# A change to a kernel

A Trainium2 kernel in raw Bass. Each change is traced through the code before it is run; then its result is given, and at the end why.

## The inputs

From the reference program:

~~~python
kernel_name = 'mk_seq_preln_d2_jaxref_r8_7530a3'
~~~

The reference program's inputs, by name, type and shape:

~~~text
L0_attn_h: float32 [4, 1024, 128]
L0_attn_Wqvk: float32 [128, 384]
L0_attn_Wo: float32 [128, 128]
L0_ffn_router_w: float32 [128, 8]
L0_ffn_gate_proj: float32 [8, 128, 352]
L0_ffn_up_proj: float32 [8, 128, 352]
L0_ffn_down_proj: float32 [8, 352, 128]
L1_attn_w_q: float32 [128, 128]
L1_attn_w_k: float32 [128, 32]
L1_attn_w_v: float32 [128, 32]
L1_attn_w_o: float32 [128, 128]
L1_attn_g: float32 [128]
L1_ffn_W1: float32 [128, 512]
L1_ffn_b1: float32 [512]
L1_ffn_quantum_phases: float32 [512]
L1_ffn_quantum_weights_real: float32 [512]
L1_ffn_quantum_weights_imag: float32 [512]
L1_ffn_W2: float32 [512, 128]
L1_ffn_b2: float32 [128]
~~~

## The kernel

This version passes the check below. Parts that the changes do not touch are left out, as marked.

~~~python
from contextlib import ExitStack
import numpy as np
import concourse.bass as bass
from concourse import mybir
F32 = mybir.dt.float32
I32 = mybir.dt.int32
BF16 = mybir.dt.bfloat16
ALU = mybir.AluOpType
ACT = mybir.ActivationFunctionType
AX = mybir.AxisListType.X
P = 128
B, S, D = 4, 1024, 128
H, HD, KV = 16, 8, 4
T = B * S // P
GT = 4
NG = T // GT
GW = GT * P
# ... lines 18 to 24 left out
ROW = D + 2
# ... lines 26 to 31 left out
LN_EPS = 1e-5
# ... lines 33 to 36 left out
SPL = 3
# ... lines 38 to 47 left out
TWO_ONES = float(np.uint32(0x3F803F80).view(np.float32))
AT_ONE = 1
class Chain:
    def __init__(self, eng, sem, own_wait=False):
        self.eng, self.sem, self.start, self.n, self.own_wait = eng, sem, 0, 0, own_wait
    def done(self, ins):
        self.n += 1
        ins.then_inc(self.sem, 1)
        self.eng.wait_ge(self.sem, self.start + self.n)
        if self.own_wait:
            self.eng.nop(nofuse=True)
# ... lines 59 to 157 left out
def build(nc, h_in, Wqvk, Wo0, router_w, gate_proj, up_proj, down_proj, w_q, w_k, w_v, w_o, g_rms,
# ... lines 159 to 166 left out
    with ExitStack() as ctx:
        def sb(name, shape, dt=F32):
            return ctx.enter_context(nc.sbuf_tensor(name, shape, dt))
        def sem(name):
            return ctx.enter_context(nc.semaphore(name))
        x = sb("x", [P, T, D])
        attn = sb("attn", [P, T, D])
# ... lines 174 to 180 left out
        negmax = sb("negmax", [P, SPL, 32], BF16)
        negrest = sb("negrest", [P, 32])
        negmaxT = sb("negmaxT", [SPL * 32, P], BF16)
        rden = sb("rden", [P, 4, 4])
        spare = Q[:, :, :, :].rearrange("p s j n -> p (s j n)").bitcast(F32)
        hT_all = spare[:, 0:B * S]
# ... lines 187 to 193 left out
        rows = sb("rows", [P, 2, 2, GT, ROW])
        rows_flat = rows[:, :, :, :, :].rearrange("p a c t w -> p (a c t w)")
# ... lines 196 to 198 left out
        act1 = spare[:, B * S:B * S + FC * GW].rearrange("p (c n) -> p c n", c=FC)
        spare_k = K[:, :, :, :].rearrange("p s j n -> p (s j n)").bitcast(F32)
        hid, arg, turns = (spare_k[:, n * FC * GW:(n + 1) * FC * GW].rearrange("p (c n) -> p c n", c=FC)
# ... lines 202 to 224 left out
        BT = T // B
        stats_b = sb("stats_b", [P, BT, 6])
        mv_all = sb("mv_all", [P, T, 2])
        rstd_all = sb("rstd_all", [P, T])
        rtmp_b = sb("rtmp_b", [P, T])
        power_b = sb("power_b", [P, T // B])
# ... lines 231 to 239 left out
        tokens2 = rows_flat[:, 0:GW].rearrange("p (t d) -> p t d", t=GT)
        hT = sb("hT", [P, GW])
        aT = sb("aT", [P, GW])
        qk32 = probs[:, 0:2, :]
# ... lines 244 to 249 stand in the diff
        shifted = sb("shifted", [P, 2, GT, E])
        exped = sb("exped", [P, 2, GT, E])
        mine = sb("mine", [P, 2, 2, GT, E])
        picked = sb("picked", [P, GU, GT, E], BF16)
# ... lines 254 to 259 left out
        mv_r = sb("mv_r", [P, NG, GT, 2])
        rtmp_r = sb("rtmp_r", [P, NG, GT])
        rstd_r = sb("rstd_r", [P, NG, GT])
# ... lines 263 to 294 left out
        y = rows_flat[:, 2 * GT * ROW:2 * GT * ROW + GW].rearrange("p (t d) -> p t d", t=GT)
        ps = ctx.enter_context(nc.psum_tensor("ps", [P, 8, 512], F32))
# ... lines 297 to 307 left out
        x_in = [sem(f"x_in{b}") for b in range(B)]
        wqvk_in, w_in = sem("wqvk_in"), sem("w_in")
        consts, k_ones = sem("consts"), sem("k_ones")
        rstd_first = sem("rstd_first")
        vec, pool_own = sem("vector_own"), sem("gpsimd_own")
        names = ("normed", "turned", "h_ready", "stats_ready", "rstd_ready", "q_out", "k_out", "v_out",
                 "qk_sb", "v_taken", "hi_done", "rest_done", "mid_done", "split_done", "scores", "max_done",
                 "negmax_ready", "negmaxT_psum", "negmaxT_ready", "negmax_rows", "scoresT", "exp_done", "pv_done",
                 "o_copied", "o_turned", "attn_done")
        from_one = ("rstd_ready", "qk_sb", "v_taken", "rest_done", "split_done", "o_copied", "o_turned",
                    "attn_done")
        s = [{n: sem(f"{n}{l}") for n in names} for l in range(2)]
        for l in range(2):
            s[l]["parts_written"] = [sem(f"parts_written{l}_{half}") for half in range(2)]
        loaded = [[sem(f"loaded{l}_{k}") for k in range(SLOTS)] for l in range(2)]
        pre = {n: sem("pre_" + n) for n in
               ("turned", "copied", "small", "small_read", "stats", "rstd", "normed", "exped", "picked", "indexed",
                "tables")}
        scattered = [[sem(f"scattered{v}_{choice}") for choice in range(2)] for v in range(GU)]
        ex = {n: sem("ex_" + n) for n in
              ("turned", "h_ready", "gate", "up", "silu", "mul", "act_turned", "act_ready", "down", "y_ready", "target", "padded")}
        tile_in = [sem(f"tile_in{k}") for k in range(TS)]
        tile_out = [sem(f"tile_out{k}") for k in range(YS)]
        y_loaded = [sem(f"y_loaded{par}") for par in range(2)]
        y_taken, filled = sem("y_taken"), sem("filled")
        ff = {n: sem("ff_" + n) for n in
              ("attn_staged", "a_turned", "a_ready", "wo_out", "added", "stats", "rstd", "normed", "turned", "h_ready",
               "hidden", "arg", "hid", "turns", "reduced", "sine", "mixed", "relu", "y_out", "y_ready", "stored")}
        theta = {n: sem("theta_" + n) for n in ("reduced", "sines")}
        weights = [
# ... lines 338 to 348 left out
        def ones_rows(a, b):
            return K[64:96, a:b, :, :].rearrange("p s j n -> p (s j n)").bitcast(F32)
        def apart(eng):
            eng.nop(nofuse=True)
        def rows_sent(eng, u, choice):
            eng.wait_ge(scattered[u % GU][choice], 16 * GT * (u // GU + 1))
        @block.sync
        def _(sp):
            for b in range(B):
                tiles = slice(b * BT, (b + 1) * BT)
# ... lines 359 to 364 stand in the diff
                k = n % TS
                if t == 0:
                    sp.wait_ge(pre["tables"], g + 1)
                    sp.wait_ge(s[0]["o_turned"], 2 * (NQ - 3) + AT_ONE)
                    for v in range(GU):
                        for choice in range(2):
                            sp.wait_ge(scattered[v][choice], 16 * GT * (g + 1))
                if n >= TS:
                    sp.wait_ge(ex["turned"], n - TS + 1)
                    sp.wait_ge(ex["y_ready"], n - TS + 1)
                    sp.wait_ge(ex["target"], n - TS + 1)
                row = sp.value_load(row_of[0:1, g, t:t + 1], min_val=0, max_val=(E + 1) * CAP - P)
                sp.dma_start(x_tile[:, k, :], dispatch[g][bass.ds(row, P), :]).then_inc(tile_in[k], 16)
            def load_back(u):
                par = u % 2
                if u % GU == 0:
                    last = TILES * (u // GU + 1)
                    for k in range(YS):
                        sp.wait_ge(tile_out[k], 16 * len(range(k, last, YS)))
                if u >= 2:
                    sp.wait_ge(y_taken, u - 1)
                tokens_of = returned.rearrange("(t p k) d -> p t k d", p=P, k=2)
                sp.dma_start(y_in[:, par, :, :, :], tokens_of[:, u * GT:(u + 1) * GT, :, :]).then_inc(y_loaded[par], 16)
            for l in range(2):
                sl = s[l]
                def load(b, q):
                    for a in range(SPL):
                        heads = q_parts[l][a, :, bass.ts(b, S)].rearrange("(h i) n -> i h n", i=HD)
                        heads = heads[:, 4 * q:4 * q + 4, :] if l == 0 else heads[:, q:H:KV, :]
                        for r in range(SPL):
                            row = (a * SPL + r) * HD
                            sp.dma_start(Q[row:row + HD, q, :, :], heads).then_inc(loaded[l][q], 16)
                            keys = k_parts[l][r, :, bass.ts(b, S)].rearrange("(h i) n -> i h n", i=HD)
                            keys = keys[:, 4 * q:4 * q + 4, :] if l == 0 else keys[:, q:q + 1, :]
                            sp.dma_start(K[row:row + HD, q, 0:keys.shape[1], :], keys).then_inc(loaded[l][q], 16)
                    w = (HD + 1) * (4 if l == 0 else 1)
                    sp.dma_start(V[:, q, :, 0:w], v1[:, bass.ts(b, 8), w * q:w * q + w]).then_inc(loaded[l][q], 16)
                def negmax_rows(q, g):
                    sp.wait_ge(sl["negmaxT_ready"], g + 1)
                    sp.dma_start(Q[CROSS:KROWS, q, :, :].rearrange("c j (i n) -> c (j i) n", n=P),
                                 negmaxT[:, :]).then_inc(sl["negmax_rows"], 16)
                sp.wait_ge(k_ones, 2)
                sp.wait_ge(sl["v_taken"], 2 + AT_ONE)
                for half in range(2):
                    sp.wait_ge(sl["parts_written"][half], 32)
                for q in range(2):
                    load(0, q)
                sp.wait_ge(sl["v_taken"], NG + AT_ONE)
                for half in range(2):
                    sp.wait_ge(sl["parts_written"][half], 32 * (NG // 2))
                load(0, 2)
                negmax_rows(0, 0)
                def batch(b, final):
                    for q in range(4):
                        g = 4 * b + q
                        if q == 0 or not final:
                            sp.wait_ge(sl["o_turned"], 2 * g + AT_ONE)
# ... lines 422 to 424 left out
                for b in range(B - 1):
                    batch(b, False)
                batch(B - 1, True)
                if l == 0:
# ... lines 429 to 433 left out
                    for u in range(len(BACK), NG):
                        load_back(u)
            for u in range(NG):
                sp.wait_ge(ff["y_ready"], u + 1 + AT_ONE)
                sp.dma_start(out_dram[:, bass.ts(u, GT), :], y[:, :, :]).then_inc(ff["stored"], 16)
            sp.wait_ge(ff["stored"], 16 * NG + AT_ONE)
# ... lines 440 to 445 stand in the diff
            own.done(pool.memset(power[:, :], -0.5))
            own.done(pool.memset(power_b[:, :], -0.5))
            for m in (ident, identb):
                pool.affine_select(out=m[:, :], in_=m[:, :], compare_op=ALU.not_equal, fill=1.0, base=0,
                                   pattern=[[-1, P]], channel_multiplier=1).then_inc(consts, 1)
            pool.affine_select(out=causal[:, :], in_=causal[:, :], compare_op=ALU.is_ge, fill=MASKED, base=0,
# ... lines 452 to 457 stand in the diff
            own.done(pool.memset(upto[:, :, :], 0.0))
            own.done(pool.affine_select(out=tri[:, :], in_=tri[:, :], compare_op=ALU.is_ge, fill=1.0, base=0,
                                        pattern=[[-1, P]], channel_multiplier=1))
            own.done(pool.affine_select(out=upto[:, :, :], in_=upto[:, :, :], compare_op=ALU.is_ge, fill=1.0, base=-1,
# ... lines 462 to 467 left out
            pool.sem_inc(consts, 1)
            def inverse(ready, done, u, tmp=rtmp[:, :], var=mv[:, :, 1], to=rstd[:, :]):
                pool.wait_ge(ready, u + 1)
                apart(pool)
                own.done(pool.tensor_scalar(tmp, var, LN_EPS, 1.0, ALU.add, ALU.mult))
                pool.tensor_tensor(to, tmp, power[:, :], ALU.pow).then_inc(done, 1)
            def scatter_rows(u, n):
# ... lines 475 to 478 left out
                apart(pool)
                to = bass.IndirectOffsetOnAxis(ap=index[:, v, n // GT, n % GT:n % GT + 1], axis=0)
                pool.indirect_dma_start(dispatch[u // GU][:, :], to, rows[:, u % 2, n // GT, n % GT, :], None)\
# ... lines 482 to 484 left out
            def second_copy(u):
# ... lines 486 to 488 left out
                apart(pool)
                own.done(pool.tensor_scalar(rows[:, u % 2, 1, :, 0:D], rows[:, u % 2, 0, :, 0:D], 1.0, 0.0, ALU.mult, ALU.add))
                for choice in range(2):
                    own.done(pool.iota(rows[:, u % 2, choice, :, D].bitcast(I32), pattern=[[2 * P, GT]],
# ... lines 493 to 499 left out
            def scatter_tile(n):
                k = n % YS
                pool.wait_ge(ex["y_ready"], n + 1)
                pool.wait_ge(ex["target"], n + 1)
                apart(pool)
# ... lines 505 to 518 stand in the diff
                var = mv1[:, :, 1]
                own.done(pool.tensor_scalar(rtmp1[:, :], var, LN_EPS, 1.0, ALU.add, ALU.mult))
                own.done(pool.tensor_tensor(rms[:, :], rtmp1[:, :], power[:, :], ALU.pow))
                own.done(pool.tensor_tensor(rtmp1[:, :], var, rms[:, :], ALU.mult))
                own.done(pool.tensor_tensor(rtmp1[:, :], rtmp1[:, :], rms[:, :], ALU.mult))
                own.done(pool.tensor_scalar(rtmp1[:, :], rtmp1[:, :], RMS_EPS, 1.0, ALU.add, ALU.mult))
                own.done(pool.tensor_tensor(rtmp1[:, :], rtmp1[:, :], power[:, :], ALU.pow))
                own.done(pool.tensor_tensor(rstd_all[:, bass.ts(u, GT)], rms[:, :], rtmp1[:, :], ALU.mult))
                pool.sem_inc(s[1]["rstd_ready"], 1)
            def write_parts(l):
                sl = s[l]
                rows_k = P if l == 0 else KV * HD
                for v in range(NG // 2):
                    for half in range(2):
                        u = 2 * v + half
                        if l == 1 and len(TAKE) + u < NG:
# ... lines 535 to 546 stand in the diff
            fills = (E + 1) * CAP // (FILL * P)
            for g in range(NGRP):
                for c in range(fills):
                    pool.wait_ge(s[0]["attn_done"], (g * fills + c) * 7 // 8 + 1 + AT_ONE)
                    place_of = dispatch[g][c * FILL * P:(c + 1) * FILL * P, :].rearrange("(p r) w -> p (r w)", p=P)
# ... lines 552 to 561 left out
            pool.wait_ge(s[0]["o_turned"], 2 * (NQ - 2) + AT_ONE)
            apart(pool)
            own.done(pool.memset(acts[:, :, F0:F0P], 0.0))
            pool.sem_inc(ex["padded"], 1)
# ... lines 566 to 576 left out
            def turn_counts(u, c):
                pool.wait_ge(ff["arg"], FC * u + c + 1 + AT_ONE)
                apart(pool)
                own.done(pool.tensor_scalar(turns[:, c, :], arg[:, c, :], 1.0, ROUND, ALU.mult, ALU.add))
                pool.tensor_scalar(turns[:, c, :], turns[:, c, :], -ROUND, 1.0,
                                   ALU.add, ALU.mult).then_inc(ff["turns"], 1)
            def add_b2(u):
                pool.wait_ge(ff["stored"], 16 * u + AT_ONE)
                pool.tensor_tensor(y[:, :, :], x[:, bass.ts(u, GT), :],
                                   b2r[:, :].unsqueeze(1).broadcast_to([P, GT, D]), ALU.add)\
# ... lines 587 to 598 left out
            for v in range(NG - 3):
                feed_forward(v + 1)
            feed_forward(NG - 2, more=False)
            feed_forward(NG - 1, following=False, more=False)
            feed_forward(NG, now=False, following=False, more=False)
        @block.tensor
        def _(pe):
            def turn(src, bank, done):
                for k in range(GT):
                    last = pe.transpose(ps[:, bank, k * P:(k + 1) * P], src[:, k, :], ident[:, :])
                last.then_inc(done, 1)
            def project(l):
# ... lines 611 to 620 left out
                def projected(u, half):
                    h, bank = (hT, aT)[half], 4 * half
                    pe.wait_ge(sl["h_ready"], u + 1)
                    if not isinstance(u, int) or u >= 2:
                        pe.wait_ge(read, 2 * u - 2 + AT_ONE)
                        pe.wait_ge(sl["v_taken"], u - 1 + AT_ONE)
# ... lines 627 to 643 left out
                pe.wait_ge(read, 2 * NG - 2 + AT_ONE)
                pe.wait_ge(sl["v_taken"], NG - 1 + AT_ONE)
            def attention(l):
                sl, hd = s[l], LAYERS[l]
                G, nB = hd.G, 4 * hd.G
                rows = HD + 1
# ... lines 650 to 665 left out
                def borrowed(k, g):
                    for kind, h in hd.readers[k]:
                        if kind == "ON":
                            pe.wait_ge(sl["attn_done"], 2 * g + h + 1 + AT_ONE)
                        else:
                            pe.wait_ge(sl["negmaxT_ready"], g + 2)
                def free(k, g):
# ... lines 673 to 691 left out
                def pv(g, q, m):
                    h, t = hd.groups[m]
                    c = hd.cols(m)
                    if t == 0:
                        pe.wait_ge(sl["o_copied"], 2 * g + h + AT_ONE)
# ... lines 697 to 710 left out
                def out_turn(g, h, bank):
                    pe.wait_ge(sl["o_copied"], 2 * g + h + 1 + AT_ONE)
# ... lines 713 to 728 left out
                def batch(b, final):
                    for q in range(4):
# ... lines 731 to 733 left out
                        for ev in hd.events:
                            if ev[0] == "B":
                                pass_b(g, q, ev[1], ev[2])
                            elif ev[0] == "A":
                                k = ev[1]
                                if k == 0:
                                    for kind, h in hd.readers[32]:
                                        assert kind == "ON"
                                        pe.wait_ge(sl["attn_done"], 2 * g + h - 1 + AT_ONE)
# ... lines 743 to 760 left out
                            elif ev[0] == "MT" and more_1:
                                free(ev[2], g)
                                pe.wait_ge(sl["attn_done"], 2 * g + ev[3] + AT_ONE)
                                negmax_turn(g + 1, turn_bank(ev[2]))
                            elif ev[0] == "OT":
                                free(ev[2], g)
                                pe.wait_ge(sl["attn_done"], 2 * g + ev[1] + AT_ONE)
                                pe.wait_ge(sl["negmaxT_ready"], g + 1 + (ev[3] if more_1 else 0))
                                out_turn(g, ev[1], turn_bank(ev[2]))
                pe.wait_ge(sl["rest_done"] if l == 0 else sl["qk_sb"], 2 * NG + AT_ONE)
                pe.wait_ge(sl["v_taken"], NG + AT_ONE)
# ... lines 772 to 774 left out
                pe.wait_ge(sl["attn_done"], 2 * NQ + AT_ONE)
# ... lines 776 to 780 left out
            def route(g, step):
                first, second = ((1, 3), (6, 7))[g]
                for kind, u in ROUTE["tensor"][g].get(step, ()):
                    if kind in ("T1", "T2"):
                        pe.wait_ge(pre["copied"], TURNS[kind, u])
                        if kind == "T1":
                            pe.wait_ge(s[0]["attn_done"], 2 * 4 * (u // 2 + 1) + AT_ONE)
# ... lines 788 to 901 left out
            def ff_hidden(u, c):
                if c == 0:
                    pe.wait_ge(ff["h_ready"], u + 1)
                if not isinstance(u, int) or u > 0:
                    pe.wait_ge(ff["hid"], FC * u + c + 1 - FC)
                pe.matmul(ps[:, 2 + c, :], w1[:, c * P:(c + 1) * P], hT_all[:, bass.ts(u, GW)],
                          start=True, stop=True).then_inc(ff["hidden"], 1)
            def ff_out(u, c):
                pe.wait_ge(ff["relu"], FC * u + c + 1)
                if c == 0:
                    pe.wait_ge(ff["y_ready"], u + AT_ONE)
# ... lines 913 to 916 left out
            def feed_forward(u, before=True, now=True, following=True, more=True):
# ... lines 918 to 930 left out
                if now:
                    ff_hidden(u, 3)
                if before:
                    ff_out(u - 1, 2)
# ... lines 935 to 943 stand in the diff
            project(1)
            attention(1)
            feed_forward(0, before=False)
            for v in range(NG - 3):
                feed_forward(v + 1)
            feed_forward(NG - 2, more=False)
            feed_forward(NG - 1, following=False, more=False)
            feed_forward(NG, now=False, following=False, more=False)
# ... lines 952 to 959 stand in the diff
                sl = s[l]
                nh = H if l == 0 else KV
                rows = (P, P if l == 0 else KV * HD)
                def input_of(u, half):
                    h = (hT, aT)[half]
                    act.wait_ge(sl["turned"], u + 1)
                    if not isinstance(u, int) or u >= 2:
                        act.wait_ge(sl["v_out"], u - 1)
                    if l == 0:
                        act.activation(h[:, :], ps[:, 4 * half, :], ACT.Copy).then_inc(sl["h_ready"], 1)
                    else:
                        act.activation(h[:, :], ps[:, 4 * half, :], ACT.Copy, scale=gcol[:, 0:1])\
# ... lines 972 to 979 stand in the diff
                            act.wait_ge(sl[("q_out", "k_out")[n]], u + 1)
                            src = ps[0:r, 4 * half + 1 + n, :]
# ... lines 982 to 988 stand in the diff
                                   ps[:, 4 * half + 3, 0:GT * nh * HD].rearrange("p (t h i) -> p t h i", t=GT, i=HD),
                                   ACT.Copy).then_inc(sl["v_taken"], 1)
# ... lines 991 to 997 stand in the diff
                for half in range(2):
                    input_of(half, half)
                if l == 1:
                    for k in range(YS):
# ... lines 1002 to 1004 left out
                for v in range(NG // 2 - 2):
                    for half in range(2):
                        body(v + 1, half, True)
                for half in range(2):
                    body(NG // 2 - 1, half, False)
            def attention(l):
                sl, hd = s[l], LAYERS[l]
                G, nB = hd.G, 4 * hd.G
                def negmax_copy(g, bank):
                    act.wait_ge(sl["negmaxT_psum"], g + 1)
                    if not isinstance(g, int) or g > 0:
                        act.wait_ge(sl["negmax_rows"], 16 * g)
                    act.activation(negmaxT[:, :], ps[0:SPL * 32, bank, 0:P // 2].bitcast(BF16),
                                   ACT.Copy).then_inc(sl["negmaxT_ready"], 1)
                negmax_copy(0, turn_bank(1))
                def batch(b, final):
                    for q in range(4):
                        g = 4 * b + q
                        for ev in hd.events:
                            if ev[0] == "B":
# ... lines 1025 to 1032 left out
                            elif ev[0] == "OC":
                                act.wait_ge(sl["pv_done"], G * g + hd.last_of_half[ev[1]] + 3)
                                act.activation(oT[:, :], ps[:, PV_BANK, :], ACT.Copy)\
# ... lines 1036 to 1042 left out
                for b in range(B - 1):
                    batch(b, False)
                batch(B - 1, True)
            def route(g, step):
                first = (1, 6)[g]
                for kind, u in ROUTE["scalar"][g].get(step, ()):
# ... lines 1049 to 1058 left out
                    act.activation((aT if kind == "CP1" else hT)[:, :], ps[:, first, :], ACT.Copy)\
                        .then_inc(pre["copied"], 1)
            def take_tile(n):
# ... lines 1062 to 1064 left out
                act.activation(hT_tile[:, n % 2, :], ps[:, 5, 0:P], ACT.Copy)\
# ... lines 1066 to 1071 left out
            def weigh_tile(n):
# ... lines 1073 to 1077 left out
                act.activation(y_tile[:, k, :], ps[:, 5, P:2 * P], ACT.Copy, scale=x_tile[:, n % TS, D + 1:D + 2])\
# ... lines 1079 to 1095 left out
            def ff_prepare(u, stage, early=False):
                first, third = (1, 1) if early else (0, 7)
                if stage == 0:
                    act.wait_ge(ff["a_turned"], u + 1 + AT_ONE)
                    act.activation(aT[:, :], ps[:, first, :], ACT.Copy).then_inc(ff["a_ready"], 1)
# ... lines 1101 to 1107 stand in the diff
            project(1)
            attention(1)
            def hidden(u, c):
                act.wait_ge(ff["hidden"], FC * u + c + 1)
                if not isinstance(u, int) or u > 0:
# ... lines 1113 to 1141 left out
            for v in range(NG - 3):
                feed_forward(v + 1)
            feed_forward(NG - 2, more=False)
            feed_forward(NG - 1, following=False, more=False)
            feed_forward(NG, now=False, following=False, more=False)
        @block.vector
        def _(dve):
            own = Chain(dve, vec)
            dve.memset(ones_rows(2, 4), TWO_ONES).then_inc(k_ones, 1)
            for l in range(2):
                dve.sem_inc(s[l]["pv_done"], 2)
            def reduce_angle(dst, src):
                own.done(dve.tensor_scalar(tc1[:, :], src, 1.0 / TWO_PI, ROUND, ALU.mult, ALU.add))
                own.done(dve.tensor_scalar(tc1[:, :], tc1[:, :], ROUND, None, ALU.subtract))
                own.done(dve.scalar_tensor_tensor(tc2[:, :], tc1[:, :], -C1, src, ALU.mult, ALU.add))
                own.done(dve.scalar_tensor_tensor(tc2[:, :], tc1[:, :], -C2, tc2[:, :], ALU.mult, ALU.add))
                own.done(dve.tensor_scalar(dst, tc2[:, :], PI_IN, -PI_IN, ALU.min, ALU.max))
            def phases_terms():
                dve.wait_ge(w_in, 16 * len(weights))
                reduce_angle(thr[:, :], th[:, :])
                own.done(dve.tensor_scalar(thc[:, :], thr[:, :], float(np.pi / 2), None, ALU.add))
                own.done(dve.scalar_tensor_tensor(argb[:, :], b1c[:, :], 0.1, thr[:, :], ALU.mult, ALU.add))
                own.done(dve.tensor_scalar(argb[:, :], argb[:, :], 1.0 / TWO_PI, None, ALU.mult))
                reduce_angle(thc[:, :], thc[:, :])
                dve.tensor_copy(thc[:, :], thc[:, :]).then_inc(theta["reduced"], 1)
            def phases_coefficient():
                dve.wait_ge(theta["sines"], 2)
                own.done(dve.tensor_tensor(cos_th[:, :], cos_th[:, :], wrl[:, :], ALU.mult))
                own.done(dve.tensor_tensor(sin_th[:, :], sin_th[:, :], wim[:, :], ALU.mult))
                own.done(dve.tensor_tensor(cos_th[:, :], cos_th[:, :], sin_th[:, :], ALU.add))
                own.done(dve.scalar_tensor_tensor(coef[:, :], cos_th[:, :], 0.1, wim[:, :], ALU.mult, ALU.mult))
            def statistics(u, ready, to=mv):
                apart(dve)
# ... lines 1175 to 1177 left out
                apart(dve)
# ... lines 1179 to 1181 left out
            def normalise(u, rstd_ready, dst, done):
                dve.wait_ge(rstd_ready, u + 1)
                for k in range(GT):
                    last = dve.tensor_scalar(dst[:, k, :], x[:, u * GT + k, :], mv[:, k, 0:1], rstd[:, k:k + 1],
                                             ALU.subtract, ALU.mult)
                last.then_inc(done, 1)
            def project(l):
                sl = s[l]
                rows = (P, P if l == 0 else KV * HD)
                def statistics_of_batch(b):
                    dve.wait_ge(x_in[b], 16)
                    apart(dve)
                    for k in range(BT):
                        last = dve.bn_stats(stats_b[:, k, :], x[:, b * BT + k, :])
                    own.done(last)
                    apart(dve)
                    for k in range(BT):
                        last = dve.bn_aggr(mv_all[:, b * BT + k, :], stats_b[:, k, :])
                    own.done(last)
                    dve.sem_inc(sl["stats_ready"], 1)
# ... lines 1202 to 1209 stand in the diff
                        last = dve.tensor_scalar(tokens[:, k, :], x[:, u * GT + k, :], mv_all[:, u * GT + k, 0:1],
                                                 rstd_all[:, bass.ds(u * GT + k, 1)], ALU.subtract, ALU.mult)
                    last.then_inc(sl["normed"], 1)
                def body(u, half, more):
                    src = [ps[0:rows[n], 4 * half + 1 + n, :] for n in range(2)]
                    if l == 1:
                        for n, out_sem in enumerate(("q_out", "k_out")):
                            dve.wait_ge(sl[out_sem], u + 1)
                            dve.wait_ge(sl["rest_done"], 2 * u + AT_ONE)
                            dve.tensor_tensor(qk32[0:rows[n], n, :], src[n], ropeT[0:rows[n], half * GW:(half + 1) * GW],
                                              ALU.mult).then_inc(sl["qk_sb"], 1)
                            src[n] = qk32[0:rows[n], n, :]
                    if more:
                        norm(u + 2)
# ... lines 1224 to 1247 stand in the diff
                sl, hd = s[l], LAYERS[l]
                def row_max(quad, j, i, par):
                    n = 32 * quad + 8 * j + i
                    dve.wait_ge(sl["scores"], n + 1)
                    dve.tensor_reduce(rowmax[:, par, 8 * j + i:8 * j + i + 1], score_a(i % 2)[:, 0:hd.keys(i)],
                                      AX, ALU.max).then_inc(sl["max_done"], 1)
                def negmax_split(g, par):
                    dve.wait_ge(sl["max_done"], 32 * g + 32)
                    if not isinstance(g, int) or g > 0:
                        dve.wait_ge(sl["negmaxT_psum"], g)
                    mx = rowmax[:, par, :]
                    own.done(dve.tensor_scalar(negmax[:, 0, :], mx, -1.0, None, ALU.mult))
                    own.done(dve.scalar_tensor_tensor(negrest[:, :], mx, -1.0, negmax[:, 0, :],
                                                      ALU.mult, ALU.subtract))
                    own.done(dve.tensor_copy(negmax[:, 1, :], negrest[:, :]))
# ... lines 1263 to 1268 stand in the diff
                    dst = attn[:, bass.ds(8 * b + 4 * h, 4), :]
                    dst = dst.rearrange("p k (a c i) -> p k a c i", a=4, c=4)
                    dst = dst[:, :, q, :, :] if l == 0 else dst[:, :, :, q, :]
                    dve.tensor_tensor(dst, o[:, :, :, 0:HD], rden[:, :, :].unsqueeze(3).broadcast_to([P, 4, 4, HD]),
                                      ALU.mult).then_inc(sl["attn_done"], 1)
# ... lines 1274 to 1278 left out
                def batch(b, final):
                    for q in range(4):
                        g = 4 * b + q
                        more_1, more_2 = not (final and q == 3), not (final and q >= 2)
                        for ev in hd.events:
# ... lines 1284 to 1293 left out
                            elif ev[0] == "PV" and final and q == 3 and ev[1] in EARLY["vector"][l]:
                                dve.wait_ge(sl["attn_done"], 2 * 4 + AT_ONE)
# ... lines 1296 to 1298 left out
                for b in range(B - 1):
                    batch(b, False)
                batch(B - 1, True)
# ... lines 1302 to 1306 left out
            def add_out(u, n, second):
                dve.wait_ge(pre["small"], n + 1)
                xs = x[:, u * GT:(u + 1) * GT, :]
                tell(dve.tensor_tensor(xs, xs, ps[:, second, :].rearrange("p (t d) -> p t d", t=GT), ALU.add),
# ... lines 1311 to 1315 left out
            def join_statistics(u):
                apart(dve)
# ... lines 1318 to 1320 left out
            def norm_rows(u, half):
# ... lines 1322 to 1325 left out
                for k in range(2 * half, 2 * half + 2):
                    last = dve.tensor_scalar(rows[:, u % 2, 0, k, 0:D], x[:, u * GT + k, :], mv_r[:, u, k, 0:1],
                                             rstd_r[:, u, k:k + 1], ALU.subtract, ALU.mult)
                if half == 1:
                    last.then_inc(pre["normed"], 1)
            def shift_logits(u, n, second):
# ... lines 1332 to 1336 left out
                tell(dve.tensor_tensor(shifted[:, u % 2, :, :], lg, over_e(r1[:, :]), ALU.subtract),
                     pre["small_read"], n + 1)
            def choose(kind, u):
# ... lines 1340 to 1342 left out
                if kind == "R1":
                    dve.wait_ge(pre["exped"], u + 1)
                    own.done(dve.tensor_reduce(r1[:, :], exped[:, par, :, :], AX, ALU.add))
# ... lines 1346 to 1399 left out
            def tile_table(kind, g, n, second):
# ... lines 1401 to 1428 left out
                else:
# ... lines 1430 to 1432 left out
                    dve.tensor_scalar(skip[:, g, :], t_row[:, :], SKIP, None, ALU.mult).then_inc(pre["tables"], 1)
# ... lines 1434 to 1504 left out
            def statistics_rms(u):
                dve.wait_ge(s[1]["rstd_ready"], u + AT_ONE)
# ... lines 1507 to 1514 left out
                dve.tensor_copy(mv_all[:, bass.ts(u, GT), :], mv1[:, :, :]).then_inc(s[1]["stats_ready"], 1)
            def ff_prepare(u, stage, early=False):
                second = 3 if early else 1
                if stage == 0:
                    dve.wait_ge(ff["a_turned"], u + AT_ONE)
                    dve.tensor_copy(tokens[:, :, :], attn[:, bass.ts(u, GT), :]).then_inc(ff["attn_staged"], 1)
# ... lines 1521 to 1535 left out
            dve.wait_ge(s[1]["attn_done"], 2 * NQ + AT_ONE)
# ... lines 1537 to 1545 left out
            def finish(u):
                dve.wait_ge(ff["y_out"], FC * u + 2 * FC)
                dve.wait_ge(ff["added"], u + 1)
                dve.tensor_tensor(y[:, :, :], y[:, :, :], ps[:, 6, :].rearrange("p (t d) -> p t d", t=GT),
                                  ALU.add).then_inc(ff["y_ready"], 1)
# ... lines 1551 to 1597 left out
~~~

## The check

Each version is built for the chip and then run in the instruction-level simulator with its race detector on. The run must end, and the outputs must be finite and agree with the reference within bounds. A version can fail by a data race, a semaphore race, a deadlock, NaN or inf, wrong values, a read of memory that it has not written, or a refusal by the build. The simulator fills memory that was never written with NaN and refuses most reads of bytes that still belong to an earlier tile. The race detector takes semaphore waits and drains, with what follows from them, as order. Queue order serves between TensorE's matmuls and transposes, except in the row-tile case below; on another engine it does not order a compute instruction's write after an earlier compute instruction's read, whatever the distance. It also counts as data races, when nothing orders them, two engines on one PSUM bank and 32-partition quadrant, reads included; two matmuls from different row tiles of one tiling mode into one bank and quadrant; and two Pool instructions in which different Q7 cores both read or both write the same 16 partitions, the cores being counted from each operand's start partition. A wait on an engine's compute instruction covers its earlier compute instructions. Most reads of SBUF or PSUM bytes last written under another tensor's name are refused, padding included.

## Change 1, to the kernel above

~~~diff
--- before.py
+++ after.py
@@ -244,6 +244,12 @@
         rest = probs[:, 2:4, :]
         parts = spare[:, B * S:B * S + 2 * SPL * GW].bitcast(BF16)\
             .rearrange("p (two a c n) -> p two a c n", two=2, a=2, c=SPL)
+        parts_ahead = attn[:, :, :].rearrange("p t d -> p (t d)")[:, 0:2 * SPL * GW].bitcast(BF16)\
+            .rearrange("p (two a c n) -> p two a c n", two=2, a=2, c=SPL)
+        def parts_of(l, u):
+            if l == 0 and u % 4 >= 2:
+                return parts_ahead[:, u % 2, :, :, :]
+            return parts[:, u % 2, :, :, :]
         tri = sb("tri", [P, P], BF16)
         ones = sb("ones", [P, P], BF16)
         upto = sb("upto", [P, E, E])
@@ -359,6 +365,8 @@
                 sp.dma_start(x[:, tiles, :], x_dram[:, tiles, :]).then_inc(x_in[b], 16)
             for semaphore in starting:
                 sp.sem_inc(semaphore, 1)
+            for dst, source in weights:
+                sp.dma_start(dst, source).then_inc(w_in, 16)
             sp.sem_inc(ff["y_out"], FC)
             def load_tile(g, t):
                 n = TILES * g + t
@@ -440,6 +448,15 @@
         @block.gpsimd
         def _(pool):
             own = Chain(pool, pool_own, own_wait=True)
+            def inverse_of_batch(b):
+                pool.wait_ge(s[0]["stats_ready"], b + 1)
+                apart(pool)
+                tiles = slice(b * BT, (b + 1) * BT)
+                own.done(pool.tensor_scalar(rtmp_b[:, tiles], mv_all[:, tiles, 1], LN_EPS, 1.0, ALU.add, ALU.mult))
+                own.done(pool.tensor_tensor(rstd_all[:, tiles], rtmp_b[:, tiles], power_b[:, :], ALU.pow))
+                pool.sem_inc(rstd_first if b == 0 else s[0]["rstd_ready"], 1)
+            own.done(pool.memset(ones_rows(0, 2), TWO_ONES))
+            pool.sem_inc(k_ones, 1)
             own.done(pool.memset(ident[:, :], 0.0))
             own.done(pool.memset(identb[:, :], 0.0))
             own.done(pool.memset(causal[:, :], 0.0))
@@ -452,6 +469,7 @@
                                pattern=[[-1, P]], channel_multiplier=1).then_inc(consts, 1)
             pool.memset(v1[:, :, HD::HD + 1], 1.0).then_inc(consts, 1)
             pool.wait_ge(consts, 4)
+            inverse_of_batch(0)
             apart(pool)
             own.done(pool.memset(tri[:, :], 0.0))
             own.done(pool.memset(ones[:, :], 1.0))
@@ -505,14 +523,6 @@
                 at = bass.IndirectOffsetOnAxis(ap=target[:, n % TS:n % TS + 1], axis=0)
                 pool.indirect_dma_start(returned[:, :], at, y_tile[:, k, :], None,
                                         bounds_check=2 * B * S - 1, oob_is_err=False).then_inc(tile_out[k], 16)
-            def inverse_of_batches():
-                for b in range(B):
-                    pool.wait_ge(s[0]["stats_ready"], b + 1)
-                    apart(pool)
-                    tiles = slice(b * BT, (b + 1) * BT)
-                    own.done(pool.tensor_scalar(rtmp_b[:, tiles], mv_all[:, tiles, 1], LN_EPS, 1.0, ALU.add, ALU.mult))
-                    own.done(pool.tensor_tensor(rstd_all[:, tiles], rtmp_b[:, tiles], power_b[:, :], ALU.pow))
-                    pool.sem_inc(rstd_first if b == 0 else s[0]["rstd_ready"], 1)
             def inverse_rms(u):
                 pool.wait_ge(s[1]["stats_ready"], u + 1)
                 apart(pool)
@@ -535,12 +545,11 @@
                             inverse_rms(len(TAKE) + u)
                         pool.wait_ge(sl["split_done"], 2 * u + 2 + AT_ONE)
                         pool.dma_start(q_parts[l][:, :, bass.ts(u, GW)].rearrange("c p n -> p c n"),
-                                       parts[:, half, 0, :, :]).then_inc(sl["parts_written"][half], 16)
+                                       parts_of(l, u)[:, 0, :, :]).then_inc(sl["parts_written"][half], 16)
                         pool.dma_start(k_parts[l][:, :, bass.ts(u, GW)].rearrange("c p n -> p c n"),
-                                       parts[0:rows_k, half, 1, :, :]).then_inc(sl["parts_written"][half], 16)
-            own.done(pool.memset(ones_rows(0, 2), TWO_ONES))
-            pool.sem_inc(k_ones, 1)
-            inverse_of_batches()
+                                       parts_of(l, u)[0:rows_k, 1, :, :]).then_inc(sl["parts_written"][half], 16)
+            for b in range(1, B):
+                inverse_of_batch(b)
             write_parts(0)
             pool.wait_ge(w_in, 16 * len(weights))
             some = wg[:, :, :].rearrange("p e f -> p (e f)")[:, 0:FILL * ROW]
@@ -935,9 +944,10 @@
                     ff_out(u - 1, 3)
                 if now:
                     ff_out(u, 0)
-            pe.wait_ge(consts, 5)
+            pe.wait_ge(consts, 4)
             pe.wait_ge(wqvk_in, 16)
             project(0)
+            pe.wait_ge(consts, 5)
             pe.wait_ge(w_in, 16 * len(weights))
             attention(0)
             experts()
@@ -952,8 +962,6 @@
         @block.scalar
         def _(act):
             act.dma_start(wqvk[:, :], Wqvk).then_inc(wqvk_in, 16)
-            for dst, src in weights:
-                act.dma_start(dst, src).then_inc(w_in, 16)
             for l in range(2):
                 act.sem_inc(s[l]["exp_done"], 3)
             def project(l):
@@ -972,8 +980,9 @@
                             .then_inc(sl["h_ready"], 1)
                 def body(v, half, more):
                     u = 2 * v + half
-                    if not isinstance(v, int) or v > 0:
-                        act.wait_ge(sl["parts_written"][half], 32 * v)
+                    free = v - 1 if l == 0 else v
+                    if free > 0:
+                        act.wait_ge(sl["parts_written"][half], 32 * free)
                     for n in range(2):
                         r = rows[n]
                         if l == 0:
@@ -982,7 +991,7 @@
                         else:
                             act.wait_ge(sl["qk_sb"], 2 * u + n + 1 + AT_ONE)
                             src = qk32[0:r, n, :]
-                        act.activation(parts[0:r, half, n, 0, :], src, ACT.Copy).then_inc(sl["hi_done"], 1)
+                        act.activation(parts_of(l, u)[0:r, n, 0, :], src, ACT.Copy).then_inc(sl["hi_done"], 1)
                     act.wait_ge(sl["v_out"], u + 1)
                     act.activation(v1[:, bass.ts(u, GT), 0:nh * (HD + 1)]
                                    .rearrange("p t (h i) -> p t h i", i=HD + 1)[:, :, :, 0:HD],
@@ -991,7 +1000,7 @@
                     for n in range(2):
                         r = rows[n]
                         act.wait_ge(sl["rest_done"], 2 * u + n + 1 + AT_ONE)
-                        act.activation(parts[0:r, half, n, 1, :], rest[0:r, n, :], ACT.Copy)\
+                        act.activation(parts_of(l, u)[0:r, n, 1, :], rest[0:r, n, :], ACT.Copy)\
                             .then_inc(sl["mid_done"], 1)
                     if more:
                         input_of(u + 2, half)
@@ -1101,7 +1110,6 @@
                 else:
                     act.wait_ge(ff["turned"], u + 1)
                     act.activation(hT_all[:, bass.ts(u, GW)], ps[:, third, :], ACT.Copy).then_inc(ff["h_ready"], 1)
-            act.wait_ge(consts, 5)
             project(0)
             attention(0)
             experts()
@@ -1202,8 +1210,10 @@
                 def norm(u):
                     if l == 1:
                         dve.wait_ge(sl["rstd_ready"], u + 1 + AT_ONE)
-                    elif isinstance(u, int) and u < 2:
+                    elif u < 2:
                         dve.wait_ge(rstd_first, 1)
+                    else:
+                        dve.wait_ge(sl["rstd_ready"], u // 2 + AT_ONE)
                     if not isinstance(u, int) or u > 0:
                         dve.wait_ge(sl["turned"], u)
                     for k in range(GT):
@@ -1224,24 +1234,25 @@
                     dve.wait_ge(sl["split_done"], 2 * u + AT_ONE)
                     for n in range(2):
                         dve.wait_ge(sl["hi_done"], 2 * u + n + 1)
-                        dve.tensor_tensor(rest[0:rows[n], n, :], src[n], parts[0:rows[n], half, n, 0, :], ALU.subtract)\
+                        dve.tensor_tensor(rest[0:rows[n], n, :], src[n], parts_of(l, u)[0:rows[n], n, 0, :], ALU.subtract)\
                             .then_inc(sl["rest_done"], 1)
                     for n in range(2):
                         dve.wait_ge(sl["mid_done"], 2 * u + n + 1)
-                        dve.tensor_tensor(parts[0:rows[n], half, n, 2, :], rest[0:rows[n], n, :],
-                                          parts[0:rows[n], half, n, 1, :], ALU.subtract).then_inc(sl["split_done"], 1)
+                        dve.tensor_tensor(parts_of(l, u)[0:rows[n], n, 2, :], rest[0:rows[n], n, :],
+                                          parts_of(l, u)[0:rows[n], n, 1, :], ALU.subtract).then_inc(sl["split_done"], 1)
                 if l == 0:
-                    for b in range(B):
-                        statistics_of_batch(b)
+                    statistics_of_batch(0)
                 norm(0)
                 norm(1)
                 if l == 0:
-                    dve.wait_ge(sl["rstd_ready"], B - 1 + AT_ONE)
+                    statistics_of_batch(1)
                 for v in range(NG // 2 - 1):
                     for half in range(2):
                         if l == 1 and len(TAKE) + 2 * v + half < NG:
                             combine(len(TAKE) + 2 * v + half)
                         body(2 * v + half, half, True)
+                        if l == 0 and half == 0 and v + 2 < B:
+                            statistics_of_batch(v + 2)
                 for half in range(2):
                     body(NG - 2 + half, half, False)
             def attention(l):
@@ -1263,6 +1274,9 @@
                     dve.tensor_tensor(negmax[:, 2, :], negrest[:, :], negmax[:, 1, :], ALU.subtract)\
                         .then_inc(sl["negmax_ready"], 1)
                 def normalise_out(g, b, q, h, bank):
+                    if l == 0 and g == 0 and h == 0:
+                        for half in range(2):
+                            dve.wait_ge(sl["parts_written"][half], 32 * (NG // 2))
                     dve.wait_ge(sl["o_turned"], 2 * g + h + 1 + AT_ONE)
                     o = ps[:, bank, :].rearrange("p (k j c) -> p k j c", k=4, c=32)
                     own.done(dve.reciprocal(rden[:, :, :], o[:, :, :, HD]))
~~~

### Trace

1. The hunks in order.
   - New view `parts_ahead` over `attn`, and `parts_of(l, u)`, which selects it for layer 0 when `u % 4 >= 2`.
   - SP now issues the `weights` DMAs (`w_in`).
   - Pool: `inverse_of_batch(b)` replaces `inverse_of_batches`. `ones_rows(0, 2)` with its `k_ones` increment moves to the front, and batch 0 is inverted after `consts` 4.
   - `write_parts` stores from `parts_of`. Batches 1 to 3 are inverted just before `write_parts(0)`.
   - PE waits `consts` 4 before `project(0)` and 5 after it.
   - ACT loses the weights DMAs and its `consts` 5 wait. Its reuse wait on `parts_written` becomes `32 * free`, with `free = v - 1` in layer 0.
   - DVE: `norm` waits per batch on `rstd_ready`, statistics interleave with `body`, and `parts` becomes `parts_of`.
   - `normalise_out` waits `parts_written` 128 on both halves before its first write of `attn`.

2. Does the view fit? `attn` is [128, 32, 128], so 4096 fp32 per partition. The view takes 2*3*512 = 3072 fp32, or 6144 bf16, equal to 2*2*3*512. It fits. Each `[:, 0, :, :]` and `[0:rows_k, 1, :, :]` on the sliced view has the rank of the old index. Operands stay bf16 in SBUF, legal for ACT, DVE and Pool DMA. The name is `attn` at write and read, and each part is written before it is stored.

3. Who holds which slot in layer 0? u = 0, 1 use `parts` (v=0). u = 2, 3 use `parts_ahead` (v=1). u = 4, 5 use `parts` again (v=2). u = 6, 7 use `parts_ahead` again (v=3). Reuse at v=2 needs the stores of v=0; reuse at v=3 needs those of v=1. The thresholds `32 * free` are 32 and 64, which name the right amount if increments arrive in order of v. That condition is examined in step 6.

4. Can the interleaving deadlock? `rstd_ready` starts at 1 and batches 1, 2, 3 raise it to 2, 3, 4.
   - `norm(2)`, in `body(0)`, needs 1+1 = 2. Batch 1 statistics precede the loop.
   - `norm(4)`, in `body(2)`, needs 3. Batch 2 statistics follow `body(0)` (v=0, `v + 2 < B`).
   - `norm(6)`, in `body(4)`, needs 4. Batch 3 statistics follow `body(2)`.
   - Pool reaches `write_parts(0)` only after `stats_ready` 4, so after DVE has issued all of `body(2)`. Bodies 0 to 2 need nothing from `write_parts`: ACT with v=0 or 1 has `free <= 0` and skips the wait.

   There is no cycle, and the last trips, `norm(6)` and `norm(7)`, both find 4.

5. What order did the old code give `parts_written`? ACT waited `32 * v` before its `hi` write for v. DVE waits `hi_done` and `mid_done` from ACT before `split_done`, and Pool waits `split_done` at `2 * u + 2 + AT_ONE` before issuing the two DMAs. So the v=1 stores of a half were issued only after that half's count had reached 32. At most two stores per semaphore were in flight, and a wait for 32 could only mean v=0.

6. Does something still order v=0's stores before v=1's in the new code? Follow half 0. Pool for u=0 waits `split_done` 3, then issues `q_parts` and `k_parts` stores, each +16 on `parts_written[0]`. For u=1 it does likewise on half 1. For u=2 it waits `split_done` 7, then issues two more on `parts_written[0]`.
   - `split_done` 7 comes from DVE `body(2)`, fed by ACT body v=1, which has no `parts_written` wait now.
   - PE's printed waits in `projected` are on `h_ready`, `read` and `v_taken`. Its left-out lines are not guessed at.
   - Pool itself has no wait on `parts_written` in `write_parts`; `inverse_rms` there is only for l == 1.
   - By step 4, `split_done` for u=2 is imminent or already there when Pool starts u=0, so the stores of u=0, 1, 2 go out nearly back to back.

   Nothing printed holds them apart.

7. Which waits then mix increments? SP has `for half in range(2): sp.wait_ge(sl["parts_written"][half], 32)` before `load(0, q)` for q 0 and 1, and these read `q_parts` columns 0 to 1023, i.e. u = 0 and 1. With four DMAs in flight on `parts_written[0]`, 32 can be reached from u=2's increments together with part of u=0's. ACT's wait for 32 at v=2, guarding the overwrite of `parts[..., half 0]`, is exposed the same way. The v=3 wait for 64 is exposed in turn: v=2's increments are ordered only behind that doubtful 32.

8. Could the shared Pool queue supply the order? The Trainium skill's DMA page says DMAs on one engine or queue are not ordered in completion. It warns specifically that two DMAs in flight sharing one semaphore let a later one's early completions fill the count, and asks for one semaphore per in-flight slot. The old discipline met that; the new one shares a semaphore between `parts` and `parts_ahead`. This suspicion ends as a finding: a wait that different increments can meet.

9. The `attn` guard: `normalise_out` at g=0, h=0 waits 32*4 = 128 on each half, the full total of four v's times 32, so every increment is required. That covers all reads of `parts_ahead` before `attn` is overwritten. SP's later wait of `32 * (NG // 2)` is likewise a total and is sound.

10. `consts`: PE's 4 covers three `affine_select`s and the `v1` memset, whose Pool predecessors were completed through `own.done`. The fifth increment follows Pool's own wait for 4, so 4 is unambiguous. ACT without `consts` 5 writes columns 0:HD of each head of `v1`, while Pool writes column HD; they are disjoint. SP reads `v1` after `v_taken`, which follows `v_out` from PE, which follows `consts` 4.

11. `power_b` is completed by `own.done` before `inverse_of_batch(0)`. DVE's `statistics_of_batch(1)` writes `mv_all` tiles 8 to 15 while Pool reads 0 to 7: disjoint. `stats_b` is reused by DVE behind `own.done`. Moving the weights to SP keeps `w_in` at 16 per DMA and every wait on it takes the full total.

12. Weighing: shapes, deadlock, the `attn` overwrite and the constants close. What remains is `parts_written[half]`, whose partial thresholds 32 and 64 lost the ordering formerly given by ACT's wait before v=1. It is met first at SP's wait for 32 and ACT's wait at v=2, and the missing order holds on every schedule, whereas stale data would depend on timing. The forecast is a semaphore race; the remaining doubt is whether the detector treats completions of one Pool queue as ordered.

Verdict before the run: it fails with a semaphore race (chance of passing: 12 in 100).

### Result

The version failed with a semaphore race.

~~~text
SemaphoreRace: SP (I-100) waits for semaphore $163 parts_written0_0 >= 32, which can be met by Pool (I-2275) (incremented it to 16), Pool (I-2276) (incremented it to 32) and also by Pool (I-2281) (incremented it to 48), Pool (I-2282) (incremented it to 64): on hardware the wait may pass after either.
~~~

## Trying a fix

Steps 6 and 7 found it: SP's wait for 32 on `parts_written0_0` should count I-2275 and I-2276 (u=0), but I-2281 and I-2282 (u=2) are unordered. Pool needs a wait for `32 * v` before each round; that covers both halves, SP's 32 and ACT's 32 and 64.

~~~diff
--- before.py
+++ after.py
@@ -545,4 +545,6 @@
                             inverse_rms(len(TAKE) + u)
                         pool.wait_ge(sl["split_done"], 2 * u + 2 + AT_ONE)
+                        if v > 0:
+                            pool.wait_ge(sl["parts_written"][half], 32 * v)
                         pool.dma_start(q_parts[l][:, :, bass.ts(u, GW)].rearrange("c p n -> p c n"),
                                        parts_of(l, u)[:, 0, :, :]).then_inc(sl["parts_written"][half], 16)
~~~

Each round's stores are issued after the previous rounds' increments, so every partial threshold has one meaning, while ACT keeps its extra buffer. Pool waits only for DMAs already issued, so no cycle arises; layer 1 already had this order through ACT, and no semaphore is added. The `rstd_ready` thresholds look ordered through DVE's own waits. The remaining risk is a second fault in the interleaving, the early `consts` wait or left-out readers. Chance of passing: 85 in 100.

The patched version passed the check.

The pass confirms that the one wait in `write_parts` closes the race at every partial threshold the check reads; the patched version was not run on a chip. It cures the fault, and ACT keeps the extra buffer. Given up is the overlap of a half's stores with its previous round's, and later stores queue behind Pool's wait. In layer 1 the wait adds no order. A semaphore per buffer would keep the overlap.

## Why change 1 failed

The deciding rule is on the Trainium skill's DMA page: when two DMAs in flight share one semaphore, the later one's engine completions can fill the count, and one Pool queue does not order completions. Before the change, ACT's wait for `32 * v` ahead of its `hi` write held back `split_done`, and so the next stores of that half.

A chip can be harmed: SP could load `q_parts` or `k_parts` columns before they land, or ACT could overwrite `parts` while it is still being read (neither outcome was run).

The trace in hindsight. The forecast was right, and by the real cause. Step 6 decided it: `split_done` thresholds 3 and 7 recount correctly, and nothing printed separates the u=0 and u=2 stores. Step 5 named the old protection, and step 7 the wait that was reported. Step 6 left unseen PE lines open; the message settles that nothing there restored the order. It also settles step 12's doubt: the detector does not take the increments of these stores on one semaphore as ordered by the Pool queue. The ACT waits for 32 and 64 that step 7 adds are not named in the message; the patched version leaves both in place, and they pass once Pool orders the stores.

To carry over. When a buffer ring is deepened and its reuse wait is loosened, check whether that wait also kept successive DMAs on a shared semaphore apart; every partial threshold on it, at other engines too, must still be reachable only by the intended transfers.
